# A change to a kernel

A Trainium2 kernel in raw Bass. Each change is traced through the code before it is run; then its result is given, and at the end why.

## The inputs

From the reference program:

~~~python
kernel_name = 'mk_adj_resnorm_d2_adj_r2_de5e19'
_drawn_inputs = setup_inputs
def setup_inputs(seed: int=0):
    np.random.seed(seed)
    _w = jnp.asarray
    def _rec_inputs():
        import jax
        import jax.numpy as jnp
        _gk = jax.random.key(seed)
        x = -9.806e-05 + 1 * jax.random.normal(jax.random.fold_in(_gk, 1), (2048, 64), jnp.float32)
        _a = jax.random.bernoulli(jax.random.fold_in(_gk, 2), 0.000976562, (2048, 2048))
        _af = _a.astype(jnp.float32)
        adj = _af
        return (x, adj)
    x, adj = _rec_inputs()
    def _L0_gnn_setup():
        import jax, jax.numpy as jnp
        import numpy as np
        N, D_IN, D_OUT = (4096, 64, 64)
        MAX_NEIGH = 100
        DECAY = 0.5
        key = jax.random.key(seed)
        k1, k2, k3, k4 = jax.random.split(key, 4)
        stdv = 1.0 / np.sqrt(D_OUT)
        inputs = {'input': jax.random.normal(k1, (N, D_IN), dtype=jnp.float32), 'adj': jax.random.randint(k2, (N, N), 0, 2).astype(jnp.float32), 'weight': jax.random.uniform(k3, (D_IN, D_OUT), minval=-stdv, maxval=stdv, dtype=jnp.float32), 'bias': jax.random.uniform(k4, (D_OUT,), minval=-stdv, maxval=stdv, dtype=jnp.float32)}
        return inputs
    _L0_gnn_all = _L0_gnn_setup()
    _L0_gnn_in = {k: v for k, v in _L0_gnn_all.items() if k in ('weight', 'bias')}
    del _L0_gnn_all
    def _L1_gnn_setup():
        import jax, jax.numpy as jnp
        import numpy as np
        N, D_IN, D_OUT = (8192, 64, 64)
        AVG_DEG = 32.0
        L2_EPS = 1e-12
        key = jax.random.key(seed)
        kx, ka, kw, kb = jax.random.split(key, 4)
        X = jax.random.normal(kx, (N, D_IN), dtype=jnp.float32)
        adj = (jax.random.uniform(ka, (N, N)) < AVG_DEG / N).astype(jnp.float32)
        bound = 1.0 / np.sqrt(2 * D_IN)
        W = jax.random.uniform(kw, (2 * D_IN, D_OUT), dtype=jnp.float32, minval=-bound, maxval=bound)
        b = jax.random.uniform(kb, (D_OUT,), dtype=jnp.float32, minval=-bound, maxval=bound)
        return {'X': X, 'adj': adj, 'W': W, 'b': b}
    _L1_gnn_all = _L1_gnn_setup()
    _L1_gnn_in = {k: v for k, v in _L1_gnn_all.items() if k in ('W', 'b')}
    del _L1_gnn_all
    return {'x': x, 'adj': adj, 'L0_gnn_weight': _L0_gnn_in['weight'], 'L0_gnn_bias': _L0_gnn_in['bias'], 'L1_gnn_W': _L1_gnn_in['W'], 'L1_gnn_b': _L1_gnn_in['b']}
def setup_inputs(seed=0):
    import zlib
    import numpy as np
    out = dict(_drawn_inputs(seed))
    spreads = {}
    factors = {'L1_gnn_b': 3.942}
    for name, (base, spread) in spreads.items():
        noise = np.random.default_rng([zlib.crc32(name.encode()), seed]).standard_normal(out[name].shape)
        drawn = base * np.exp(spread * noise) if base else spread * noise
        out[name] = jnp.asarray(drawn.astype(out[name].dtype))
    for name, factor in factors.items():
        out[name] = (out[name] * factor).astype(out[name].dtype)
    return out
~~~

## The kernel

This version passes the check below. Parts that the changes do not touch are left out, as marked.

~~~python
from contextlib import ExitStack
import concourse.bass as bass
from concourse import mybir
P = 128
N, D = 2048, 64
NB = N // P
PARTS = 3
PD = PARTS * D
CH = 512
RT = CH // P
Q = N // CH
QB = 4
RING = 7
TURNED = 4
PARAMS_AT = 5
GATES = (8, 10, 11)
FLIGHT = 2
WRING = 4
LAG = 3
BEHIND = 5
LEAD = 2
STEPS = 2 * NB
TICKS = STEPS + BEHIND
ENDS = (NB - 1 + LAG + LEAD, NB - 1 + LAG + LEAD + BEHIND + 1)
PT = NB // 2
XT0 = 6
SUP0 = 8
TS = 256
NEIGH = 100
EXP1 = 128
LN_EPS = 1e-5
SS_MIN = 1e-24
SUP_SCALE = 2.0 ** (127 - NEIGH)
BATCHES = ((0, 4), (4, 8), (8, 12), (12, 14), (14, 16))
LAST = (4,)
STORES = (0, 1, 2, 4, 3)
ALU = mybir.AluOpType
ACT = mybir.ActivationFunctionType
AX_X = mybir.AxisListType.X
# ... lines 40 to 42 left out
def build(nc, x, adj, w0, b0, w1, b1, out):
    with ExitStack() as ctx:
        def sb(name, shape, dt):
            return ctx.enter_context(nc.sbuf_tensor(name, shape, dt))
        def psum(name, shape, dt):
            return ctx.enter_context(nc.psum_tensor(name, shape, dt))
        def sem(name):
            return ctx.enter_context(nc.semaphore(name))
        stage = sb("stage", [P, RING, RT, QB * P], F32)
        adjT = sb("adjT", [P, Q, QB, RT, QB, P], BF16)
        nat = sb("nat", [P, TURNED, RT, QB * P], BF16)
        wts = sb("wts", [P, 2, WRING, CH], BF16)
        xs = sb("xs", [P, NB, D], F32)
        sup = sb("sup", [P, NB, PD], F32)
        x1 = sb("x1", [P, NB, D], F32)
        x1T = sb("x1T", [P, 2, 2, P], F32)
        u1 = sb("u1", [P, NB, D], F32)
        ysp = sb("ysp", [P, NB, PD + 2], F32)
        suffix = sb("suffix", [P, P], BF16)
        rest = sb("rest", [P, P], BF16)
        ident16 = sb("ident16", [P, P], BF16)
# ... lines 64 to 70 left out
        xT = t1[:, :, :].rearrange("p (k t) d -> p k (t d)", t=2)
# ... lines 72 to 82 left out
        acc = psum("acc", [P, 2 * RT, TS], F32)
        tmp = psum("tmp", [P, 2, CH], F32)
        cnt = psum("cnt", [P, 2, CH], F32)
        agg = [acc[:, 0:RT, :], cnt[:, :, :].rearrange("p b (h n) -> p (b h) n", h=2), acc[:, RT:2 * RT, :],
               tmp[:, :, :].rearrange("p b (h n) -> p (b h) n", h=2)]
        x_loaded = [sem(f"x_loaded{h}") for h in range(2)]
        w0_loaded = sem("w0_loaded")
        par_loaded = sem("par_loaded")
        adj_loaded = [sem(f"adj_loaded{i}") for i in range(RING)]
        adj_first = sem("adj_first")
        wd_zeroed = sem("wd_zeroed")
        zeroed = sem("zeroed")
        ident32_ready = sem("ident32_ready")
        consts = sem("consts")
        table_fed = sem("table_fed")
        eps_set = sem("eps_set")
        xT_done = sem("xT_done")
        xT_ready = sem("xT_ready")
        sup_done = sem("sup_done")
        sup_hi = sem("sup_hi")
        sup_left = sem("sup_left")
        sup_ready = sem("sup_ready")
        tmp_full = sem("tmp_full")
        tmp_read = [sem(f"tmp_read{i}") for i in range(2)]
        cnt_done = [sem(f"cnt_done{i}") for i in range(2)]
        w_ready = [sem(f"w_ready{i}") for i in range(2)]
        w_used = [sem(f"w_used{i}") for i in range(2)]
        acc_read = sem("acc_read")
        measured = sem("measured")
        rooted = sem("rooted")
        x1_ready = sem("x1_ready")
        y_hi = sem("y_hi")
        y_left = sem("y_left")
        y_ready = sem("y_ready")
        diag_ready = sem("diag_ready")
        nat_loaded = [sem(f"nat_loaded{k}") for k in range(TURNED)]
        turned = [sem(f"turned{k}") for k in range(TURNED)]
# ... lines 120 to 134 left out
        stored = sem("stored")
        def group_at(m):
            k, c = (m // 2, 0) if m % 2 == 0 else ((m - BEHIND) // 2, 1)
            return (2 * (k // (NB // 2)) + c, NB // 2 - 1 - k % (NB // 2)) if 0 <= k < NB else None
        units = sorted(((4 * j + BEHIND * c, 2 * (j // QB) + c, QB - 1 - j % QB) for j in range(2 * QB) for c in range(2)))
        units = [(q, k) for _, q, k in units]
        early_units, by_dma = units[:len(units) - TURNED], units[len(units) - TURNED:]
        def wait_adj(eng, u):
            eng.wait_ge(adj_loaded[u % RING], 16 * (u // RING + 1) + (16 if u % RING == 0 else 0))
        def turned_by_dma(m):
            q, bp = group_at(m)
            return (q, bp // 2) in by_dma
        fills = []
        for m in range(TICKS):
            if m == XT0:
                fills += [("xT", 0)]
            if m == SUP0:
# ... lines 152 to 160 left out
        number = {f: i for i, f in enumerate(fills)}
        def step(q, b):
            return (q // 2) * NB + NB - 1 - b
        def batch(k):
            return slice(*BATCHES[k])
        def size(k):
            return BATCHES[k][1] - BATCHES[k][0]
        def top(a):
            return a.bitcast(BF16)[:, :, 1::2]
        def rows(q):
            return slice(q * RT, q * RT + RT)
        x_v = x.rearrange("(t p) d -> p t d", p=P)
        out_v = out.rearrange("(t p) d -> p t d", p=P)
        adj_v = adj.rearrange("(c r p) (q n) -> c q p r n", r=RT, p=P, n=QB * P)
        block = ctx.enter_context(nc.Block())
        @block.sync
        def _(sp):
            def load_x(h):
                sp.dma_start(xs[:, h * PT:(h + 1) * PT, :], x_v[:, h * PT:(h + 1) * PT, :]).then_inc(x_loaded[h], 16)
            def load_part(h, landed):
                n = slice(h * 2 * P, (h + 1) * 2 * P)
                for r in range(2):
                    sp.dma_start(stage[:, 0, 2 * r:2 * r + 2, n],
                                 adj_v[0, QB - 1][:, 2 * r:2 * r + 2, n]).then_inc(landed, 16)
            load_x(1)
            load_part(1, adj_first)
            load_part(0, adj_loaded[0])
            for u in range(1, len(early_units)):
                q, k = early_units[u]
                if u == 2:
                    load_x(0)
                if u == PARAMS_AT:
                    sp.wait_ge(wd_zeroed, 2)
                    sp.dma_start(b0row[:, :], b0.partition_broadcast(P)).then_inc(par_loaded, 16)
                    sp.dma_start(b1row[:, :], b1.partition_broadcast(P)).then_inc(par_loaded, 16)
                    for h in range(2):
                        sp.dma_start(wd1[h * D:(h + 1) * D, h, 0, :], w1[D:2 * D, :]).then_inc(par_loaded, 16)
                        sp.dma_start(wd1[h * D:(h + 1) * D, h, 1, :], w1[0:D, :]).then_inc(par_loaded, 16)
                if u >= RING:
                    oq, ok = early_units[u - RING]
                    sp.wait_ge(tmp_full, number[("adj", oq, 2 * ok)] + 1)
                sp.dma_start(stage[:, u % RING, :, :], adj_v[q, k]).then_inc(adj_loaded[u % RING], 16)
            for i, (q, k) in enumerate(by_dma):
                sp.wait_ge(nat_loaded[i], 16)
                sp.dma_start_transpose(out=adjT[:, q, k, :, :, :].rearrange("p r b n -> p (r b) n"),
                                       in_=nat[:, i, :, :].rearrange("p r n -> p (r n)")).then_inc(turned[i], 16)
            for k in STORES:
                sp.wait_ge(out_ready[k], size(k))
                sp.dma_start(out_v[:, batch(k), :], xs[:, batch(k), :]).then_inc(stored, 16)
            sp.wait_ge(stored, 16 * len(BATCHES))
        @block.gpsimd
        def _(pool):
            nc.gpsimd.memset(ident32[:], 0.0).then_inc(zeroed, 1)
            nc.gpsimd.memset(ident16[:], 0.0).then_inc(zeroed, 1)
            nc.gpsimd.memset(suffix[:], -float(EXP1)).then_inc(zeroed, 1)
            nc.gpsimd.memset(rest[:], -float(EXP1)).then_inc(zeroed, 1)
            def select(t, op, fill, s=1):
                return nc.gpsimd.affine_select(out=t[:, :], in_=t[:, :], compare_op=op, fill=fill, base=0,
                                               pattern=[[-s, P]], channel_multiplier=s)
            pool.wait_ge(zeroed, 4)
            select(ident32, ALU.not_equal, 1.0).then_inc(ident32_ready, 1)
            select(ident16, ALU.not_equal, 1.0).then_inc(consts, 1)
            pool.wait_ge(consts, 1)
            select(suffix, ALU.is_ge, 0.0).then_inc(consts, 1)
            select(rest, ALU.is_ge, 0.0, -1).then_inc(consts, 1)
            pool.wait_ge(consts, 3)
            select(suffix, ALU.not_equal, float(EXP1 * NEIGH)).then_inc(consts, 1)
            select(rest, ALU.not_equal, -float(EXP1 * (NEIGH + 1))).then_inc(consts, 1)
            nc.gpsimd.memset(power[:, :], -0.5).then_inc(power_set, 1)
            pool.wait_ge(power_set, 1)
            nc.gpsimd.memset(ysp[:, :, PD:PD + 2], 1.0).then_inc(consts, 1)
            for i, (q, k) in enumerate(by_dma):
                if i < len(GATES):
                    wait_adj(pool, GATES[i])
                else:
                    pool.wait_ge(nat_loaded[i - FLIGHT], 16)
                nc.gpsimd.dma_start(nat[:, i, :, :], adj_v[q, k]).then_inc(nat_loaded[i], 16)
            for q in range(Q):
                pool.wait_ge(cnt_done[q % 2], min(step(q, RT * q) + 2, (q // 2 + 1) * NB))
                for b in range(RT * q, RT * q + RT):
                    d = adjT[:, q, b // QB, b % RT, b % QB, :]
                    nc.gpsimd.tensor_tensor(d, d, ident16[:, :], ALU.add).then_inc(diag_ready, 1)
            def norm_power(k):
                pool.wait_ge(clamped[k], 1)
                nc.gpsimd.tensor_tensor(small[:, 3, batch(k)], square[:, batch(k)], power[:, 0:size(k)],
                                        ALU.pow).then_inc(norm_ready[k], 1)
            def spread_power(k):
                pool.wait_ge(spread_ready[k], size(k) // 2)
                nc.gpsimd.tensor_scalar(small[:, 0, batch(k)], stats[:, 0, batch(k), 2], 1.0 / D, LN_EPS, ALU.mult,
                                        ALU.add).then_inc(variance_ready[k], 1)
                pool.wait_ge(variance_ready[k], 1)
                nc.gpsimd.tensor_tensor(small[:, 1, batch(k)], small[:, 0, batch(k)], power[:, 0:size(k)],
                                        ALU.pow).then_inc(root_ready[k], 1)
            norm_power(0)
            norm_power(1)
            spread_power(0)
            norm_power(2)
            spread_power(1)
            norm_power(3)
            spread_power(2)
            spread_power(3)
        @block.scalar
        def _(act):
            act.wait_ge(wd_zeroed, 2)
            for h in range(2):
                act.dma_start(wd0[h * D:(h + 1) * D, h, :], w0).then_inc(w0_loaded, 16)
            act.wait_ge(table_fed, 1)
            act.wait_ge(eps_set, 1)
            nc.scalar.activation(root[:, 0, 0:1], square[:, 0:1], ACT.Sqrt)
            act.wait_ge(xT_done, 1)
            nc.scalar.copy(xT[:, 4:8, :], acc[:, 2:4, :].rearrange("p a (b n) -> p (a b) n", n=P)).then_inc(xT_ready, 1)
            act.wait_ge(sup_done, 1)
            nc.scalar.activation(sup[:, PT:NB, 0:D], acc[:, 6:8, :].rearrange("p a (b d) -> p (a b) d", d=D),
                                 ACT.Copy, scale=SUP_SCALE).then_inc(sup_hi, 1)
            def spread_root0(q):
                act.wait_ge(measured, 2 * (q + 1))
                nc.scalar.activation(root[:, 0, rows(q)], stats[:, 0, rows(q), 2], ACT.Sqrt, bias=eps[:, 0:1],
                                     scale=4.0 / D).then_inc(rooted, 1)
            def weights(c, n):
                act.wait_ge(cnt_done[c], n + 1)
                if n >= WRING:
                    act.wait_ge(w_used[c], n - WRING + 1)
                nc.scalar.activation(wts[:, c, n % WRING, :].bitcast(I16), cnt[:, c, :], ACT.Relu).then_inc(w_ready[c], 1)
            def copy_x1T(q):
                n = number[("x1T", q)]
                act.wait_ge(tmp_full, n + 1)
                nc.scalar.copy(x1T[:, q % 2, :, :],
                               tmp[:, n % 2, 0:2 * P].rearrange("p (k n) -> p k n", k=2)).then_inc(tmp_read[n % 2], 1)
            def y_high(q):
                n = number[("yu", q)]
                act.wait_ge(tmp_full, n + 1)
                nc.scalar.copy(ysp[:, rows(q), 0:D],
                               tmp[:, n % 2, :].rearrange("p (t s d) -> p t s d", t=RT, s=2)[:, :, 0, :]).then_inc(y_hi, 1)
            for tick in range(TICKS):
                if tick < STEPS:
                    weights(0, tick)
                for q in range(2):
                    if tick == ENDS[q] + 1:
                        spread_root0(q)
                    if tick == ENDS[q] + 3:
                        copy_x1T(q)
                    if tick == ENDS[q] + 4:
                        y_high(q)
                if tick >= BEHIND:
                    weights(1, tick - BEHIND)
            spread_root0(2)
            copy_x1T(2)
            spread_root0(3)
            y_high(2)
            copy_x1T(3)
            y_high(3)
            def weigh_u(k):
                act.wait_ge(degree_ready[k], 1)
                for t in range(*BATCHES[k]):
                    nc.scalar.activation(u1[:, t, :], u1[:, t, :], ACT.Copy,
                                         scale=degree[:, t:t + 1]).then_inc(weighted[k], 1)
            def relu(k):
                act.wait_ge(z_ready[k], 1)
                nc.scalar.activation(t1[:, batch(k), :], t0[:, batch(k), :], ACT.Relu).then_inc(relued[k], 1)
            def shift_scale(k):
                act.wait_ge(shift_ready[k], 1)
                for t in range(*BATCHES[k]):
                    nc.scalar.activation(t2[:, t, :], t1[:, t, :], ACT.Identity, bias=small[:, 2, t:t + 1],
                                         scale=small[:, 3, t:t + 1]).then_inc(scaled[k], 1)
# ... lines 325 to 329 left out
            def norm_root(k):
                act.wait_ge(clamped[k], 1)
                nc.scalar.activation(root[:, 1, batch(k)], square[:, batch(k)], ACT.Sqrt).then_inc(root_ready[k], 1)
            def spread_root(k):
                act.wait_ge(variance_ready[k], 1)
                nc.scalar.activation(root[:, 0, batch(k)], small[:, 0, batch(k)], ACT.Sqrt).then_inc(root_ready[k], 1)
# ... lines 336 to 353 left out
        def _(dve):
            steps = [0]
            def link(ins):
                steps[0] += 1
                ins.then_inc(chain, 1)
                dve.wait_ge(chain, steps[0])
            def tmp_bank(f):
                n = number[f]
                dve.wait_ge(tmp_full, n + 1)
                return tmp[:, n % 2, :]
            def spread(v):
                return v.unsqueeze(2).to_broadcast([P, v.shape[1], D])
# ... lines 366 to 376 left out
            def finish_layer0(q, part):
                v = rows(q)
                c = q % 2
                if part == 0:
                    dve.wait_ge(w_used[c], (q // 2 + 1) * NB)
                    sums = acc[:, c * RT:(c + 1) * RT, 0:PD].rearrange("p t (k d) -> p t d k", k=PARTS)
                    nc.vector.reduce_sum(t0[:, v, :], sums, AX_X).then_inc(acc_read, 1)
                if part == 1:
                    dve.wait_ge(acc_read, q + 1)
                    link(nc.vector.tensor_tensor(t0[:, v, :], t0[:, v, :], xs[:, v, :], ALU.add))
                if part == 2:
                    for stat in measure(0, v, t0):
                        stat.then_inc(measured, 1)
                if part == 3:
                    dve.wait_ge(measured, 2 * (q + 1))
                    link(nc.vector.scalar_tensor_tensor(out=t2[:, v, :], in0=spread(stats[:, 0, v, 1]), scalar=-1.0,
                                                        in1=t0[:, v, :], op0=ALU.mult, op1=ALU.add))
                if part == 4:
                    dve.wait_ge(rooted, q + 1)
                    inverse_root(v)
                    nc.vector.tensor_tensor(x1[:, v, :], t2[:, v, :], spread(small[:, 1, v]),
                                            ALU.mult).then_inc(x1_ready, 1)
                if part == 6:
                    bank = tmp_bank(("yu", q)).rearrange("p (t s d) -> p t s d", t=RT, s=2)
                    dve.wait_ge(y_hi, q + 1)
                    nc.vector.tensor_tensor(ysp[:, v, D:2 * D], bank[:, :, 0, :], top(ysp[:, v, 0:D]),
                                            ALU.subtract).then_inc(y_left, 1)
                    nc.vector.tensor_tensor(u1[:, v, :], bank[:, :, 1, :],
                                            b1row[:, :].unsqueeze(1).to_broadcast([P, RT, D]),
                                            ALU.add).then_inc(tmp_read[number[("yu", q)] % 2], 1)
                if part == 7:
                    dve.wait_ge(y_left, q + 1)
                    nc.vector.tensor_tensor(ysp[:, v, 2 * D:3 * D], ysp[:, v, D:2 * D], top(ysp[:, v, D:2 * D]),
                                            ALU.subtract).then_inc(y_ready, 1)
            nc.vector.memset(square[:, 0:1], 1.0).then_inc(table_fed, 1)
            nc.vector.memset(eps[:, :], 4 * LN_EPS).then_inc(eps_set, 1)
            nc.vector.memset(wd0[:], 0.0).then_inc(wd_zeroed, 1)
            nc.vector.memset(wd1[:], 0.0).then_inc(wd_zeroed, 1)
            for m in range(TICKS):
                if m == 2:
                    dve.wait_ge(sup_hi, 1)
                    nc.vector.scalar_tensor_tensor(out=sup[:, PT:NB, D:2 * D],
                                                   in0=acc[:, 6:8, :].rearrange("p a (b d) -> p (a b) d", d=D),
                                                   scalar=SUP_SCALE, in1=top(sup[:, PT:NB, 0:D]),
                                                   op0=ALU.mult, op1=ALU.subtract).then_inc(sup_left, 1)
                if m == 3:
                    dve.wait_ge(sup_left, 1)
                    nc.vector.tensor_tensor(sup[:, PT:NB, 2 * D:3 * D], sup[:, PT:NB, D:2 * D], top(sup[:, PT:NB, D:2 * D]),
                                            ALU.subtract).then_inc(sup_ready, 1)
                if m == XT0:
                    bank = tmp_bank(("xT", 0))
                    nc.vector.tensor_copy(xT[:, 0:4, :], bank.rearrange("p (k n) -> p k n", k=4)).then_inc(
                        tmp_read[number[("xT", 0)] % 2], 1)
                if m == SUP0:
                    bank = tmp_bank(("sup", 0))
                    nc.vector.tensor_scalar(sup[:, 0:PT, 0:D], bank.rearrange("p (t d) -> p t d", t=PT), SUP_SCALE,
                                            None, ALU.mult).then_inc(tmp_read[number[("sup", 0)] % 2], 1)
                if m == SUP0 + 1:
                    dve.wait_ge(tmp_read[number[("sup", 0)] % 2], number[("sup", 0)] // 2 + 1)
                    nc.vector.tensor_tensor(sup[:, 0:PT, D:2 * D], sup[:, 0:PT, 0:D], top(sup[:, 0:PT, 0:D]),
                                            ALU.subtract).then_inc(sup_left, 1)
                if m == SUP0 + 2:
                    dve.wait_ge(sup_left, 2)
                    nc.vector.tensor_tensor(sup[:, 0:PT, 2 * D:3 * D], sup[:, 0:PT, D:2 * D], top(sup[:, 0:PT, D:2 * D]),
                                            ALU.subtract).then_inc(sup_ready, 1)
                if m == ENDS[0] - 1:
                    dve.wait_ge(par_loaded, 16 * 6)
                    dve.wait_ge(x_loaded[0], 16)
                    dve.wait_ge(x_loaded[1], 16)
                    link(nc.vector.tensor_tensor(xs[:, :, :], xs[:, :, :],
                                                 b0row[:, :].unsqueeze(1).to_broadcast([P, NB, D]), ALU.add))
                for q in (1, 0):
                    if ENDS[q] <= m < ENDS[q] + 8:
                        finish_layer0(q, m - ENDS[q])
                if group_at(m) and not turned_by_dma(m):
                    q, bp = group_at(m)
                    bank = tmp_bank(("adj", q, bp))
                    nc.vector.tensor_copy(adjT[:, q, bp // 2, :, bp % 2 * 2:bp % 2 * 2 + 2, :],
                                          bank.bitcast(BF16).rearrange("p (r k n) -> p r k n", r=RT, k=2)).then_inc(
                        tmp_read[number[("adj", q, bp)] % 2], 1)
            for q, part in ((2, 0), (2, 1), (2, 2), (2, 3), (2, 4), (3, 0), (3, 1), (3, 2), (3, 3), (3, 4), (2, 6), (2, 7),
# ... lines 458 to 464 left out
            def need(k, name):
                dve.wait_ge(chain, made[k, name])
            def sums(k):
                g, r = BATCHES[k][0] // RT, BATCHES[k][0] % RT
                return agg[g][:, r:r + size(k), :]
# ... lines 470 to 691 left out
        def _(pe):
            def tmp_bank(f):
                n = number[f]
                if n >= 2:
                    pe.wait_ge(tmp_read[n % 2], n // 2)
                return tmp[:, n % 2, :]
            def read(f):
                n = number[f]
                pe.wait_ge(tmp_read[n % 2], n // 2 + 1)
            def transpose_adj(m):
                q, bp = group_at(m)
                u = units.index((q, bp // 2))
                if u == 0 and bp % 2 == 1:
                    pe.wait_ge(adj_first, 32)
                elif u == 0:
                    pe.wait_ge(adj_loaded[0], 32)
                else:
                    wait_adj(pe, u)
                bank = tmp_bank(("adj", q, bp)).bitcast(BF16)
                halves = stage[:, u % RING, :, :].bitcast(BF16)
                for k in range(2):
                    for r in range(RT):
                        j0 = ((2 * bp + k) % QB) * P
                        last = nc.tensor.transpose(bank[:, (2 * r + k) * P:(2 * r + k + 1) * P],
                                                   halves[:, r, 2 * j0 + 1:2 * (j0 + P):2], ident16[:, :])
                last.then_inc(tmp_full, 1)
            def where(c, n):
                return 2 * (n // NB) + c, NB - 1 - n % NB
            def block_of(q, b):
                return adjT[:, q, b // QB, :, b % QB, :]
            def count(c, n):
                q, b = where(c, n)
                if n >= 1:
                    pe.wait_ge(w_ready[c], n)
                if (q, b // QB) in by_dma:
                    pe.wait_ge(turned[by_dma.index((q, b // QB))], 16)
                else:
                    read(("adj", q, b // 2))
                if b < NB - 1:
                    nc.tensor.matmul(cnt[:, c, :], rest[:, :], block_of(q, b + 1), start=False, stop=False,
                                     skip_group_check=True)
                nc.tensor.matmul(cnt[:, c, :], suffix[:, :], block_of(q, b), start=(b == NB - 1), stop=True,
                                 skip_group_check=True).then_inc(cnt_done[c], 1)
            def weigh(c, n):
                q, b = where(c, n)
                pe.wait_ge(w_ready[c], n + 1)
                if q < 2 and b in (NB - 1, PT - 1):
                    pe.wait_ge(sup_ready, 1 if b >= PT else 2)
                if b == NB - 1 and q >= 2:
                    pe.wait_ge(acc_read, q - 1)
                for r in range(RT):
                    last = nc.tensor.matmul(acc[:, c * RT + r, 0:PD], wts[:, c, n % WRING, r * P:(r + 1) * P],
                                            sup[:, b, :].bitcast(BF16)[:, 1::2], start=(b == NB - 1 and r % 2 == 0), stop=(b == 0),
                                            skip_group_check=True)
                last.then_inc(w_used[c], 1)
            def transpose_x1(q):
                bank = tmp_bank(("x1T", q))
                pe.wait_ge(x1_ready, q + 1)
                for k in range(2):
                    t = q * RT + 2 * k
                    last = nc.tensor.transpose(bank[:, k * P:(k + 1) * P],
                                               x1[:, t:t + 2, :].rearrange("p t d -> p (t d)"), ident32[:, :])
                last.then_inc(tmp_full, 1)
            def multiply_x1(q):
                pe.wait_ge(par_loaded, 16 * 6)
                bank = tmp_bank(("yu", q))
                read(("x1T", q))
                for k in range(2):
                    last = nc.tensor.matmul(bank[:, k * TS:(k + 1) * TS], x1T[:, q % 2, k, :],
                                            wd1[:, :, :, :].rearrange("p t s d -> p (t s d)"), start=True, stop=True)
                last.then_inc(tmp_full, 1)
            started = set()
            def aggregate(g, blocks, tiles=range(RT)):
                for r in tiles:
                    t = g * RT + r
                    for b in blocks:
                        first = (g, r // 2) not in started
                        started.add((g, r // 2))
                        last = nc.tensor.matmul(agg[g][:, r, 0:PD + 1], adjT[:, g, b // QB, r, b % QB, :],
                                                ysp[:, b, 0:PD + 1].bitcast(BF16)[:, 1::2], start=first, stop=(b == NB - 1),
                                                skip_group_check=True)
                return last
            def transpose_x(h, bank):
                pe.wait_ge(x_loaded[h], 16)
                for k in range(4):
                    t = h * PT + 2 * k
                    last = nc.tensor.transpose(bank(k), xs[:, t:t + 2, :].rearrange("p t d -> p (t d)"), ident32[:, :])
                return last
            def support(h, bank):
                for k in range(4):
                    last = nc.tensor.matmul(bank(k), xT[:, 4 * h + k, :], wd0[:, :, :].rearrange("p t d -> p (t d)"),
                                            start=True, stop=True)
                return last
            def quarter(bank):
                return lambda k: bank[:, k * P:(k + 1) * P]
            def acc_bank(t):
                return lambda k: acc[:, t + k // 2, (k % 2) * P:(k % 2 + 1) * P]
            pe.wait_ge(ident32_ready, 1)
            transpose_x(1, acc_bank(2)).then_inc(xT_done, 1)
            pe.wait_ge(consts, 1)
            transpose_adj(0)
            pe.wait_ge(w0_loaded, 32)
            pe.wait_ge(xT_ready, 1)
            support(1, acc_bank(6)).then_inc(sup_done, 1)
            pe.wait_ge(consts, 6)
            early = range(0, PT)
            third = range(PT, PT + RT)
            fourth = range(PT + RT, NB)
            for tick in range(TICKS):
                if tick < STEPS:
                    count(0, tick)
                if LAG <= tick < STEPS + LAG:
                    weigh(0, tick - LAG)
                m = tick + LEAD
                if m == XT0:
                    transpose_x(0, quarter(tmp_bank(("xT", 0)))).then_inc(tmp_full, 1)
                if m == SUP0:
                    bank = tmp_bank(("sup", 0))
                    read(("xT", 0))
                    support(0, quarter(bank)).then_inc(tmp_full, 1)
                for q in range(2):
                    if m == ENDS[q] + 5:
                        transpose_x1(q)
                    if m == ENDS[q] + 6:
                        multiply_x1(q)
                if m < TICKS and group_at(m) and not turned_by_dma(m):
                    transpose_adj(m)
                if tick >= BEHIND:
                    count(1, tick - BEHIND)
                if tick >= BEHIND + LAG:
                    weigh(1, tick - BEHIND - LAG)
                if tick == STEPS + LAG - 1:
                    pe.wait_ge(y_ready, 2)
                    pe.wait_ge(diag_ready, NB)
                if STEPS < tick < STEPS + LAG:
                    pe.wait_ge(y_ready, 2)
                    pe.wait_ge(diag_ready, PT)
                    pe.wait_ge(w_ready[0], STEPS)
                    aggregate(1, early, [tick - STEPS - 1])
                if tick >= STEPS + LAG:
                    pe.wait_ge(acc_read, 3)
                    aggregate(0, early, [tick - STEPS - LAG])
            for n in range(STEPS - LAG, STEPS):
                if n > STEPS - LAG:
                    aggregate(0, early, [n - STEPS + LAG + 1])
                weigh(1, n)
            transpose_x1(2)
            aggregate(1, early, [2])
            multiply_x1(2)
            aggregate(1, early, [3])
            pe.wait_ge(acc_read, 4)
            aggregate(2, early, [0, 1])
            transpose_x1(3)
            aggregate(2, early, [2])
            multiply_x1(3)
            pe.wait_ge(y_ready, 3)
            aggregate(0, third)
            aggregate(1, third)
            pe.wait_ge(y_ready, 4)
            aggregate(0, fourth).then_inc(agg_done, 1)
            aggregate(1, fourth).then_inc(agg_done, 1)
            aggregate(2, early, [3])
            aggregate(2, third)
            aggregate(2, fourth).then_inc(agg_done, 1)
            read(("x1T", 3))
            read(("yu", 3))
            aggregate(3, range(NB), range(0, 2)).then_inc(agg_done, 1)
            aggregate(3, range(NB), range(2, RT)).then_inc(agg_done, 1)
_INS = ['x', 'adj', 'L0_gnn_weight', 'L0_gnn_bias', 'L1_gnn_W', 'L1_gnn_b']
_OUTS = [((N, D), 'float32')]
def kernel(**inputs):
# ... lines 863 to 868 left out
    for name in _INS:
        a = _np.ascontiguousarray(inputs[name])
        arrays[f"in_{name}_dram"] = a
        args.append(nc.dram_tensor(f"in_{name}_dram", a.shape, _mybir.dt.from_np(a.dtype), kind="ExternalInput").ap())
    for i, (shape, dtype) in enumerate(_OUTS):
        dt = _mybir.dt.from_np(_np.dtype(dtype))
        args.append(nc.dram_tensor(f"out_{i}_dram", shape, dt, kind="ExternalOutput").ap())
# ... lines 876 to 879 left out
~~~

## The check

Each version is built for the chip and then run in the instruction-level simulator with its race detector on. The run must end, and the outputs must be finite and agree with the reference within bounds. A version can fail by a data race, a semaphore race, a deadlock, NaN or inf, wrong values, a read of memory that it has not written, or a refusal by the build. The simulator fills memory that was never written with NaN and refuses most reads of bytes that still belong to an earlier tile.

## Change 1, to the kernel above

~~~diff
--- before.py
+++ after.py
@@ -11,19 +11,20 @@
 Q = N // CH
 QB = 4
 RING = 7
-TURNED = 4
+TURNED = 6
 PARAMS_AT = 5
-GATES = (8, 10, 11)
+GATES = (7, 8, 9)
 FLIGHT = 2
 WRING = 4
 LAG = 3
-BEHIND = 5
+BEHIND = 3
 LEAD = 2
 STEPS = 2 * NB
 TICKS = STEPS + BEHIND
+ORDER = (0, 1, 2, 3, 5, 4) + tuple(range(6, TICKS))
 ENDS = (NB - 1 + LAG + LEAD, NB - 1 + LAG + LEAD + BEHIND + 1)
 PT = NB // 2
-XT0 = 6
+XT0 = 7
 SUP0 = 8
 TS = 256
 NEIGH = 100
@@ -53,11 +54,13 @@
         nat = sb("nat", [P, TURNED, RT, QB * P], BF16)
         wts = sb("wts", [P, 2, WRING, CH], BF16)
         xs = sb("xs", [P, NB, D], F32)
-        sup = sb("sup", [P, NB, PD], F32)
+        sup32 = sb("sup32", [P, PT, D], F32)
+        left32 = sb("left32", [P, NB, D], F32)
+        sup = sb("sup", [P, NB, PD], BF16)
         x1 = sb("x1", [P, NB, D], F32)
         x1T = sb("x1T", [P, 2, 2, P], F32)
         u1 = sb("u1", [P, NB, D], F32)
-        ysp = sb("ysp", [P, NB, PD + 2], F32)
+        ysp = sb("ysp", [P, NB, PD + 2], BF16)
         suffix = sb("suffix", [P, P], BF16)
         rest = sb("rest", [P, P], BF16)
         ident16 = sb("ident16", [P, P], BF16)
@@ -89,7 +92,7 @@
         w0_loaded = sem("w0_loaded")
         par_loaded = sem("par_loaded")
         adj_loaded = [sem(f"adj_loaded{i}") for i in range(RING)]
-        adj_first = sem("adj_first")
+        adj_first = [sem(f"adj_first{r}") for r in range(RT)]
         wd_zeroed = sem("wd_zeroed")
         zeroed = sem("zeroed")
         ident32_ready = sem("ident32_ready")
@@ -101,6 +104,7 @@
         sup_done = sem("sup_done")
         sup_hi = sem("sup_hi")
         sup_left = sem("sup_left")
+        sup_mid = sem("sup_mid")
         sup_ready = sem("sup_ready")
         tmp_full = sem("tmp_full")
         tmp_read = [sem(f"tmp_read{i}") for i in range(2)]
@@ -113,6 +117,7 @@
         x1_ready = sem("x1_ready")
         y_hi = sem("y_hi")
         y_left = sem("y_left")
+        y_mid = sem("y_mid")
         y_ready = sem("y_ready")
         diag_ready = sem("diag_ready")
         nat_loaded = [sem(f"nat_loaded{k}") for k in range(TURNED)]
@@ -140,12 +145,12 @@
         units = [(q, k) for _, q, k in units]
         early_units, by_dma = units[:len(units) - TURNED], units[len(units) - TURNED:]
         def wait_adj(eng, u):
-            eng.wait_ge(adj_loaded[u % RING], 16 * (u // RING + 1) + (16 if u % RING == 0 else 0))
+            eng.wait_ge(adj_loaded[u % RING], 16 * (u // RING + 1) - (16 if u % RING == 0 else 0))
         def turned_by_dma(m):
             q, bp = group_at(m)
             return (q, bp // 2) in by_dma
         fills = []
-        for m in range(TICKS):
+        for m in ORDER:
             if m == XT0:
                 fills += [("xT", 0)]
             if m == SUP0:
@@ -165,8 +170,6 @@
             return slice(*BATCHES[k])
         def size(k):
             return BATCHES[k][1] - BATCHES[k][0]
-        def top(a):
-            return a.bitcast(BF16)[:, :, 1::2]
         def rows(q):
             return slice(q * RT, q * RT + RT)
         x_v = x.rearrange("(t p) d -> p t d", p=P)
@@ -177,17 +180,12 @@
         def _(sp):
             def load_x(h):
                 sp.dma_start(xs[:, h * PT:(h + 1) * PT, :], x_v[:, h * PT:(h + 1) * PT, :]).then_inc(x_loaded[h], 16)
-            def load_part(h, landed):
-                n = slice(h * 2 * P, (h + 1) * 2 * P)
-                for r in range(2):
-                    sp.dma_start(stage[:, 0, 2 * r:2 * r + 2, n],
-                                 adj_v[0, QB - 1][:, 2 * r:2 * r + 2, n]).then_inc(landed, 16)
+            for r in range(RT):
+                sp.dma_start(stage[:, 0, r, :], adj_v[0, QB - 1][:, r, :]).then_inc(adj_first[r], 16)
             load_x(1)
-            load_part(1, adj_first)
-            load_part(0, adj_loaded[0])
             for u in range(1, len(early_units)):
                 q, k = early_units[u]
-                if u == 2:
+                if u == 3:
                     load_x(0)
                 if u == PARAMS_AT:
                     sp.wait_ge(wd_zeroed, 2)
@@ -218,8 +216,8 @@
                 return nc.gpsimd.affine_select(out=t[:, :], in_=t[:, :], compare_op=op, fill=fill, base=0,
                                                pattern=[[-s, P]], channel_multiplier=s)
             pool.wait_ge(zeroed, 4)
+            select(ident16, ALU.not_equal, 1.0).then_inc(consts, 1)
             select(ident32, ALU.not_equal, 1.0).then_inc(ident32_ready, 1)
-            select(ident16, ALU.not_equal, 1.0).then_inc(consts, 1)
             pool.wait_ge(consts, 1)
             select(suffix, ALU.is_ge, 0.0).then_inc(consts, 1)
             select(rest, ALU.is_ge, 0.0, -1).then_inc(consts, 1)
@@ -267,11 +265,16 @@
             act.wait_ge(table_fed, 1)
             act.wait_ge(eps_set, 1)
             nc.scalar.activation(root[:, 0, 0:1], square[:, 0:1], ACT.Sqrt)
-            act.wait_ge(xT_done, 1)
-            nc.scalar.copy(xT[:, 4:8, :], acc[:, 2:4, :].rearrange("p a (b n) -> p (a b) n", n=P)).then_inc(xT_ready, 1)
-            act.wait_ge(sup_done, 1)
-            nc.scalar.activation(sup[:, PT:NB, 0:D], acc[:, 6:8, :].rearrange("p a (b d) -> p (a b) d", d=D),
-                                 ACT.Copy, scale=SUP_SCALE).then_inc(sup_hi, 1)
+            def copy_xT():
+                act.wait_ge(xT_done, 1)
+                nc.scalar.copy(xT[:, 4:8, :], acc[:, 2:4, :].rearrange("p a (b n) -> p (a b) n", n=P)).then_inc(xT_ready, 1)
+            def sup_high():
+                act.wait_ge(sup_done, 1)
+                nc.scalar.activation(sup[:, PT:NB, 0:D], acc[:, 6:8, :].rearrange("p a (b d) -> p (a b) d", d=D),
+                                     ACT.Copy, scale=SUP_SCALE).then_inc(sup_hi, 1)
+            def sup_middle():
+                act.wait_ge(sup_left, 1)
+                nc.scalar.copy(sup[:, PT:NB, D:2 * D], left32[:, PT:NB, :]).then_inc(sup_mid, 1)
             def spread_root0(q):
                 act.wait_ge(measured, 2 * (q + 1))
                 nc.scalar.activation(root[:, 0, rows(q)], stats[:, 0, rows(q), 2], ACT.Sqrt, bias=eps[:, 0:1],
@@ -291,9 +294,26 @@
                 act.wait_ge(tmp_full, n + 1)
                 nc.scalar.copy(ysp[:, rows(q), 0:D],
                                tmp[:, n % 2, :].rearrange("p (t s d) -> p t s d", t=RT, s=2)[:, :, 0, :]).then_inc(y_hi, 1)
+            def y_middle(q):
+                act.wait_ge(y_left, q + 1)
+                nc.scalar.copy(ysp[:, rows(q), D:2 * D], left32[:, rows(q), :]).then_inc(y_mid, 1)
             for tick in range(TICKS):
+                if tick == BEHIND + 1:
+                    weights(1, tick - BEHIND)
                 if tick < STEPS:
                     weights(0, tick)
+                if tick == 0:
+                    copy_xT()
+                if tick == 1:
+                    sup_high()
+                if tick == 2:
+                    sup_middle()
+                if tick == SUP0 - 1:
+                    act.wait_ge(tmp_read[number[("sup", 0)] % 2], number[("sup", 0)] // 2 + 1)
+                    nc.scalar.copy(sup[:, 0:PT, 0:D], sup32[:, :, :]).then_inc(sup_hi, 1)
+                if tick == SUP0 + 1:
+                    act.wait_ge(sup_left, 2)
+                    nc.scalar.copy(sup[:, 0:PT, D:2 * D], left32[:, 0:PT, :]).then_inc(sup_mid, 1)
                 for q in range(2):
                     if tick == ENDS[q] + 1:
                         spread_root0(q)
@@ -301,14 +321,18 @@
                         copy_x1T(q)
                     if tick == ENDS[q] + 4:
                         y_high(q)
-                if tick >= BEHIND:
+                    if tick == ENDS[q] + 5:
+                        y_middle(q)
+                if tick >= BEHIND and tick != BEHIND + 1:
                     weights(1, tick - BEHIND)
             spread_root0(2)
             copy_x1T(2)
             spread_root0(3)
             y_high(2)
+            y_middle(2)
             copy_x1T(3)
             y_high(3)
+            y_middle(3)
             def weigh_u(k):
                 act.wait_ge(degree_ready[k], 1)
                 for t in range(*BATCHES[k]):
@@ -399,29 +423,29 @@
                 if part == 6:
                     bank = tmp_bank(("yu", q)).rearrange("p (t s d) -> p t s d", t=RT, s=2)
                     dve.wait_ge(y_hi, q + 1)
-                    nc.vector.tensor_tensor(ysp[:, v, D:2 * D], bank[:, :, 0, :], top(ysp[:, v, 0:D]),
+                    nc.vector.tensor_tensor(left32[:, v, :], bank[:, :, 0, :], ysp[:, v, 0:D],
                                             ALU.subtract).then_inc(y_left, 1)
                     nc.vector.tensor_tensor(u1[:, v, :], bank[:, :, 1, :],
                                             b1row[:, :].unsqueeze(1).to_broadcast([P, RT, D]),
                                             ALU.add).then_inc(tmp_read[number[("yu", q)] % 2], 1)
                 if part == 7:
-                    dve.wait_ge(y_left, q + 1)
-                    nc.vector.tensor_tensor(ysp[:, v, 2 * D:3 * D], ysp[:, v, D:2 * D], top(ysp[:, v, D:2 * D]),
+                    dve.wait_ge(y_mid, q + 1)
+                    nc.vector.tensor_tensor(ysp[:, v, 2 * D:3 * D], left32[:, v, :], ysp[:, v, D:2 * D],
                                             ALU.subtract).then_inc(y_ready, 1)
             nc.vector.memset(square[:, 0:1], 1.0).then_inc(table_fed, 1)
             nc.vector.memset(eps[:, :], 4 * LN_EPS).then_inc(eps_set, 1)
             nc.vector.memset(wd0[:], 0.0).then_inc(wd_zeroed, 1)
             nc.vector.memset(wd1[:], 0.0).then_inc(wd_zeroed, 1)
-            for m in range(TICKS):
-                if m == 2:
+            for m in ORDER:
+                if m == BEHIND + 2:
                     dve.wait_ge(sup_hi, 1)
-                    nc.vector.scalar_tensor_tensor(out=sup[:, PT:NB, D:2 * D],
+                    nc.vector.scalar_tensor_tensor(out=left32[:, PT:NB, :],
                                                    in0=acc[:, 6:8, :].rearrange("p a (b d) -> p (a b) d", d=D),
-                                                   scalar=SUP_SCALE, in1=top(sup[:, PT:NB, 0:D]),
+                                                   scalar=SUP_SCALE, in1=sup[:, PT:NB, 0:D],
                                                    op0=ALU.mult, op1=ALU.subtract).then_inc(sup_left, 1)
-                if m == 3:
-                    dve.wait_ge(sup_left, 1)
-                    nc.vector.tensor_tensor(sup[:, PT:NB, 2 * D:3 * D], sup[:, PT:NB, D:2 * D], top(sup[:, PT:NB, D:2 * D]),
+                if m == BEHIND + 1:
+                    dve.wait_ge(sup_mid, 1)
+                    nc.vector.tensor_tensor(sup[:, PT:NB, 2 * D:3 * D], left32[:, PT:NB, :], sup[:, PT:NB, D:2 * D],
                                             ALU.subtract).then_inc(sup_ready, 1)
                 if m == XT0:
                     bank = tmp_bank(("xT", 0))
@@ -429,15 +453,15 @@
                         tmp_read[number[("xT", 0)] % 2], 1)
                 if m == SUP0:
                     bank = tmp_bank(("sup", 0))
-                    nc.vector.tensor_scalar(sup[:, 0:PT, 0:D], bank.rearrange("p (t d) -> p t d", t=PT), SUP_SCALE,
+                    nc.vector.tensor_scalar(sup32[:, :, :], bank.rearrange("p (t d) -> p t d", t=PT), SUP_SCALE,
                                             None, ALU.mult).then_inc(tmp_read[number[("sup", 0)] % 2], 1)
-                if m == SUP0 + 1:
-                    dve.wait_ge(tmp_read[number[("sup", 0)] % 2], number[("sup", 0)] // 2 + 1)
-                    nc.vector.tensor_tensor(sup[:, 0:PT, D:2 * D], sup[:, 0:PT, 0:D], top(sup[:, 0:PT, 0:D]),
+                if m == SUP0 + 2:
+                    dve.wait_ge(sup_hi, 2)
+                    nc.vector.tensor_tensor(left32[:, 0:PT, :], sup32[:, :, :], sup[:, 0:PT, 0:D],
                                             ALU.subtract).then_inc(sup_left, 1)
-                if m == SUP0 + 2:
-                    dve.wait_ge(sup_left, 2)
-                    nc.vector.tensor_tensor(sup[:, 0:PT, 2 * D:3 * D], sup[:, 0:PT, D:2 * D], top(sup[:, 0:PT, D:2 * D]),
+                if m == SUP0 + 4:
+                    dve.wait_ge(sup_mid, 2)
+                    nc.vector.tensor_tensor(sup[:, 0:PT, 2 * D:3 * D], left32[:, 0:PT, :], sup[:, 0:PT, D:2 * D],
                                             ALU.subtract).then_inc(sup_ready, 1)
                 if m == ENDS[0] - 1:
                     dve.wait_ge(par_loaded, 16 * 6)
@@ -445,7 +469,7 @@
                     dve.wait_ge(x_loaded[1], 16)
                     link(nc.vector.tensor_tensor(xs[:, :, :], xs[:, :, :],
                                                  b0row[:, :].unsqueeze(1).to_broadcast([P, NB, D]), ALU.add))
-                for q in (1, 0):
+                for q in (0, 1):
                     if ENDS[q] <= m < ENDS[q] + 8:
                         finish_layer0(q, m - ENDS[q])
                 if group_at(m) and not turned_by_dma(m):
@@ -701,12 +725,7 @@
             def transpose_adj(m):
                 q, bp = group_at(m)
                 u = units.index((q, bp // 2))
-                if u == 0 and bp % 2 == 1:
-                    pe.wait_ge(adj_first, 32)
-                elif u == 0:
-                    pe.wait_ge(adj_loaded[0], 32)
-                else:
-                    wait_adj(pe, u)
+                wait_adj(pe, u)
                 bank = tmp_bank(("adj", q, bp)).bitcast(BF16)
                 halves = stage[:, u % RING, :, :].bitcast(BF16)
                 for k in range(2):
@@ -715,6 +734,18 @@
                         last = nc.tensor.transpose(bank[:, (2 * r + k) * P:(2 * r + k + 1) * P],
                                                    halves[:, r, 2 * j0 + 1:2 * (j0 + P):2], ident16[:, :])
                 last.then_inc(tmp_full, 1)
+            def transpose_first():
+                banks = [tmp_bank(("adj", 0, NB // 2 - 1 - i)).bitcast(BF16) for i in range(2)]
+                halves = stage[:, 0, :, :].bitcast(BF16)
+                for r in range(RT):
+                    pe.wait_ge(adj_first[r], 16)
+                    for i in range(2):
+                        for k in range(2):
+                            j0 = (2 * (1 - i) + k) * P
+                            last = nc.tensor.transpose(banks[i][:, (2 * r + k) * P:(2 * r + k + 1) * P],
+                                                       halves[:, r, 2 * j0 + 1:2 * (j0 + P):2], ident16[:, :])
+                        if r == RT - 1:
+                            last.then_inc(tmp_full, 1)
             def where(c, n):
                 return 2 * (n // NB) + c, NB - 1 - n % NB
             def block_of(q, b):
@@ -741,7 +772,7 @@
                     pe.wait_ge(acc_read, q - 1)
                 for r in range(RT):
                     last = nc.tensor.matmul(acc[:, c * RT + r, 0:PD], wts[:, c, n % WRING, r * P:(r + 1) * P],
-                                            sup[:, b, :].bitcast(BF16)[:, 1::2], start=(b == NB - 1 and r % 2 == 0), stop=(b == 0),
+                                            sup[:, b, :], start=(b == NB - 1 and r % 2 == 0), stop=(b == 0),
                                             skip_group_check=True)
                 last.then_inc(w_used[c], 1)
             def transpose_x1(q):
@@ -767,8 +798,8 @@
                     for b in blocks:
                         first = (g, r // 2) not in started
                         started.add((g, r // 2))
-                        last = nc.tensor.matmul(agg[g][:, r, 0:PD + 1], adjT[:, g, b // QB, r, b % QB, :],
-                                                ysp[:, b, 0:PD + 1].bitcast(BF16)[:, 1::2], start=first, stop=(b == NB - 1),
+                        last = nc.tensor.matmul(agg[g][:, r, 0:PD + 2], adjT[:, g, b // QB, r, b % QB, :],
+                                                ysp[:, b, 0:PD + 2], start=first, stop=(b == NB - 1),
                                                 skip_group_check=True)
                 return last
             def transpose_x(h, bank):
@@ -786,21 +817,38 @@
                 return lambda k: bank[:, k * P:(k + 1) * P]
             def acc_bank(t):
                 return lambda k: acc[:, t + k // 2, (k % 2) * P:(k % 2 + 1) * P]
-            pe.wait_ge(ident32_ready, 1)
-            transpose_x(1, acc_bank(2)).then_inc(xT_done, 1)
             pe.wait_ge(consts, 1)
-            transpose_adj(0)
-            pe.wait_ge(w0_loaded, 32)
-            pe.wait_ge(xT_ready, 1)
-            support(1, acc_bank(6)).then_inc(sup_done, 1)
+            transpose_first()
             pe.wait_ge(consts, 6)
             early = range(0, PT)
             third = range(PT, PT + RT)
             fourth = range(PT + RT, NB)
-            for tick in range(TICKS):
+            def turn_adj(m):
+                if m < TICKS and group_at(m) and not turned_by_dma(m):
+                    transpose_adj(m)
+            for n in range(BEHIND):
+                count(0, n)
+                if n == 0:
+                    pe.wait_ge(ident32_ready, 1)
+                    transpose_x(1, acc_bank(2)).then_inc(xT_done, 1)
+                if n == 1:
+                    pe.wait_ge(w0_loaded, 32)
+                    pe.wait_ge(xT_ready, 1)
+                    support(1, acc_bank(6)).then_inc(sup_done, 1)
+            turn_adj(BEHIND)
+            count(0, BEHIND)
+            count(1, 0)
+            turn_adj(BEHIND + 2)
+            count(1, 1)
+            turn_adj(BEHIND + 1)
+            weigh(0, 0)
+            count(0, BEHIND + 1)
+            weigh(0, 1)
+            turn_adj(BEHIND + 3)
+            for tick in range(BEHIND + 2, TICKS):
                 if tick < STEPS:
                     count(0, tick)
-                if LAG <= tick < STEPS + LAG:
+                if tick < STEPS + LAG:
                     weigh(0, tick - LAG)
                 m = tick + LEAD
                 if m == XT0:
@@ -814,10 +862,8 @@
                         transpose_x1(q)
                     if m == ENDS[q] + 6:
                         multiply_x1(q)
-                if m < TICKS and group_at(m) and not turned_by_dma(m):
-                    transpose_adj(m)
-                if tick >= BEHIND:
-                    count(1, tick - BEHIND)
+                turn_adj(m)
+                count(1, tick - BEHIND)
                 if tick >= BEHIND + LAG:
                     weigh(1, tick - BEHIND - LAG)
                 if tick == STEPS + LAG - 1:
@@ -828,21 +874,20 @@
                     pe.wait_ge(diag_ready, PT)
                     pe.wait_ge(w_ready[0], STEPS)
                     aggregate(1, early, [tick - STEPS - 1])
-                if tick >= STEPS + LAG:
-                    pe.wait_ge(acc_read, 3)
-                    aggregate(0, early, [tick - STEPS - LAG])
             for n in range(STEPS - LAG, STEPS):
                 if n > STEPS - LAG:
-                    aggregate(0, early, [n - STEPS + LAG + 1])
+                    aggregate(1, early, [n - STEPS + LAG + 1])
                 weigh(1, n)
+            pe.wait_ge(acc_read, 3)
+            aggregate(0, early, [0, 1])
             transpose_x1(2)
-            aggregate(1, early, [2])
+            aggregate(0, early, [2])
             multiply_x1(2)
-            aggregate(1, early, [3])
+            aggregate(0, early, [3])
             pe.wait_ge(acc_read, 4)
-            aggregate(2, early, [0, 1])
+            aggregate(2, early, [0, 1, 2])
             transpose_x1(3)
-            aggregate(2, early, [2])
+            aggregate(2, early, [3])
             multiply_x1(3)
             pe.wait_ge(y_ready, 3)
             aggregate(0, third)
@@ -850,7 +895,6 @@
             pe.wait_ge(y_ready, 4)
             aggregate(0, fourth).then_inc(agg_done, 1)
             aggregate(1, fourth).then_inc(agg_done, 1)
-            aggregate(2, early, [3])
             aggregate(2, third)
             aggregate(2, fourth).then_inc(agg_done, 1)
             read(("x1T", 3))
~~~

### Trace

1. Hunks in order.
- Constants: `TURNED` 6, `GATES` (7, 8, 9), `BEHIND` 3 (so `TICKS` = 35, `ENDS` = (20, 24)), new `ORDER`, `XT0` 7.
- `sup` and `ysp` become BF16; `sup32` and `left32` are new.
- `adj_first` becomes four semaphores; `sup_mid` and `y_mid` are new.
- `wait_adj` subtracts 16 in ring slot 0; `fills` follows `ORDER`.
- Sync: the first unit loads in four row pieces; `load_x(0)` moves to u == 3.
- Pool: the `ident16` and `ident32` selects swap.
- Scalar: xT and sup copies move into ticks, with new middle copies and `weights(1, 1)` first at tick 4.
- Vector: residuals go through `left32`, and the finish order is (0, 1).
- PE: `transpose_first`, a hand-written prologue, BF16 operands, `PD + 2` columns, and a reordered aggregation tail over `acc` and `cnt`.

2. Fill numbering. `group_at` with `BEHIND` 3 gives m=0 (0,7), m=2 (0,6), m=3 (1,7), m=5 (1,6), m=4 (0,5), m=6 (0,4). These are fills 0 to 5; then xT is 6, adj m=7 is 7, sup is 8. The PE issues `transpose_first` (0, 1), `turn_adj(3)`, `turn_adj(5)`, `turn_adj(4)`, `turn_adj(6)`. The orders agree. Part of the `fills` body is left out.

3. Loads. Sorted units give ten early ones, u = 0..9, and six by DMA in groups 2 and 3. Slot 0 of `adj_loaded` is first incremented by u=7, and `wait_adj` asks 16*2-16 = 16. For u=8 and u=9 it asks 32, which the second load into slots 1 and 2 provides. Refills wait for `tmp_full` 2, 4 and 6: fills 1, 3 and 5, each the last read of the old unit. `transpose_first` waits for each `adj_first[r]` at 16 before row r. Closed.

4. Can the prologue deadlock? `count(0, 1)` needs `w_ready[0]` 1, which Scalar tick 0 gives before `copy_xT`. `support` needs `xT_ready`, given next. Scalar tick 2 runs `weights(0, 2)`, then `sup_middle` waits for `sup_left` 1. Vector reaches that at m=5 after fills 0, 1 and 2, and fill 2 is issued after `count(0, 2)`. `sup_mid` then releases m=4 after fill 3, and `sup_ready` reaches 1 before `weigh(0, 0)`. `count(0, 4)` reads fill 4, transposed before `weigh(0, 0)`. Scalar tick 4 finds `cnt_done[1]` at 2 from `count(1, 1)`. No cycle.

5. Second half of sup. Scalar tick 7 waits for `tmp_read[0]` 5, the Vector increment for fill 8. Vector m=10 waits for `sup_hi` 2, Scalar tick 9 waits for `sup_left` 2, Vector m=12 waits for `sup_mid` 2. `weigh(0, 8)`, at PE tick 11, waits for `sup_ready` 2. Every same-engine read of `sup32` or `left32` is behind a wait through Scalar. The Trainium skill warns that Vector's drain alone does not make a same-engine read-after-write safe; those waits do.

6. `left32` reuse. Part 6 for q=0 is at m=26 and overwrites rows read at m=12. The m=12 subtraction increments `sup_ready`, which `weigh(0, 8)` awaits; `w_used[0]` 16, awaited in part 0, follows. Ordered.

7. Layer-0 ticks. Vector m=24 does q=0 part 4 (needs `rooted` 1, Scalar tick 21), then q=1 part 0 (needs `w_used[1]` 16, PE tick 21). `weigh(1, 16)` at PE tick 22 waits for `acc_read` 2, which this supplies. Scalar tick 25 waits in `y_middle(0)` for part 6 at m=26, whose fill comes from PE tick 24. The chain progresses. `measure` and `inverse_root` are left out.

8. Operands and space. BF16 `sup` (192 columns) and `ysp` (194 columns) match the BF16 stationary operand; 194 fp32 columns fit a 256-column tile. Pool writes the two ones columns before `consts` 6. `nat` grows 8192 bytes, `sup32` and `left32` add 6144, and `sup` and `ysp` shrink 12352, a net 1984 bytes. The total cannot be formed from the printed allocations.

9. Tail on the `cnt` banks. `agg[1]` is `cnt[:, :, :].rearrange("p b (h n) -> p (b h) n", h=2)`: tiles 0 and 1 are in `cnt[:, 0]`, tiles 2 and 3 in `cnt[:, 1]`. Ticks 33 and 34 aggregate tiles 0 and 1 after `w_ready[0]` 32, so bank 0 is free. Are tiles 2 and 3 equally protected?

10. PE tick 34 issues `weigh(0, 31)`, `count(1, 31)` into `cnt[:, 1]`, `weigh(1, 28)`, then waits for y and diag and aggregates tile 1. The loop follows: n=29 runs `weigh(1, 29)`, which waits for `w_ready[1]` 30. At n=30, `aggregate(1, early, [n - STEPS + LAG + 1])` has tile 30-32+3+1 = 2. It writes `cnt[:, 1]`, with `start` true because (1, 1) is not in `started`. Scalar's last reader of that bank is `weights(1, 31)` at tick 34, raising `w_ready[1]` to 32.

11. Does another wait order them? `count(1, 31)` awaited only `w_ready[1]` 31. `weigh(1, 30)`, after the aggregate, awaits 31; `weigh(1, 31)` awaits 32, after tile 3 as well. `y_ready` 2 reaches back to Scalar tick 29 through `y_middle(1)`. `diag_ready` 16 rests on `cnt_done` values up to 25 on one chain and 21 on the other. None covers Scalar tick 34. The old code put aggregation of group 0 in this loop and tiles 2 and 3 of group 1 after `weigh(1, 31)`; the move lost that cover.

12. Consequence. The aggregate can overwrite counts still being read. The Trainium skill states that a TensorE write and a ScalarE read in one bank and quadrant collide, and that the hardware does not arbitrate. Tile 1's matmuls and two weigh groups probably give Scalar time, so values may survive, but time is no ordering.

13. The rest of the tail: `aggregate(0, ...)` follows `acc_read` 3 and `aggregate(2, ...)` follows `acc_read` 4, so those banks are covered. The prologue, residual and ring changes close. The fault expected first is the unordered pair on `cnt[:, 1]`, Scalar's read in `weights(1, 31)` against the PE's write of group 1 tile 2, which the race detector should report.

Verdict before the run: it fails with a data race (chance of passing: 8 in 100).

### Result

The version failed with a data race.

~~~text
PsumBankConflict: PSUM bank conflict (core 0): Activation READ(cnt) and the earlier PE WRITE(cnt) both use PSUM bank 7, partitions 0-31, and nothing orders them: the earlier instruction is PE instruction #577 and engine Activation is only synchronized with PE instructions through #556.
Prior Instruction I-1665 :  PE Matmult out=[dt.float32@cnt_set+512:[[1024, 128], [1, 194]]] in=[dt.bfloat16@ysp_set+776:[[3104, 128], [1, 194]], dt.bfloat16@adjT_set+11264:[[32768, 128], [1, 128]]] start_tensor_calc=False stop_tensor_calc=False tile_size=(128, 128) tile_position=(0, 0) 
Current Instruction I-399 : ACT Activation wait:S[w_used1]>=28 out=[dt.int16@wts_set+3584:[[4096, 128], [1, 512]]] in=[dt.float32@cnt_set+512:[[1024, 128], [1, 512]], 0, 1, 0] func=ActivationFunctionType.Relu  update:S[w_ready1]++1
~~~

## Trying a fix

Steps 10 and 11 found it: the message's `cnt_set+512` is `cnt[:, 1]`, bank 7. PE #577 is a group 1 aggregate matmul there; the Activation, held by `w_used1>=28`, is `weights(1, 31)`. The repair needs `w_ready[1]` at `STEPS` before tiles 2 and 3.

~~~diff
--- before.py
+++ after.py
@@ -877,4 +877,5 @@
             for n in range(STEPS - LAG, STEPS):
                 if n > STEPS - LAG:
+                    pe.wait_ge(w_ready[1], STEPS)
                     aggregate(1, early, [n - STEPS + LAG + 1])
                 weigh(1, n)
~~~

The 32nd `w_ready[1]` increment follows Scalar's last read of `cnt[:, 1]`, so both tiles come after it. It cannot deadlock there: `weights(1, 31)` needs `cnt_done[1]` 32 and `w_used[1]` 28, both supplied by PE work through tick 34. No space is added. The main risk is a fault in the rest of the reordered tail, or in left-out Vector code, that the stop concealed; the printed `acc_read` and `tmp_read` waits cover the other banks. Chance of passing: 86 in 100.

The patched version passed the check.

The pass confirms that the added wait orders the pair in the simulator; it was not run on a chip. It cures the fault; the second wait, at n = 31, adds nothing. It gives up `weigh(1, 30)` running before `w_ready[1]` 32. After `weigh(1, 31)` would be another place for both tiles. The forecast's "the printed `acc_read` and `tmp_read` waits cover the other banks" leaves out `cnt[:, 0]`, which `w_ready[0]` covers.

## Why change 1 failed

The rule comes from the message and the Trainium skill's PSUM page: two engines may not use the same PSUM bank and quadrant unordered. In the first kernel the loop aggregated group 0, in the `acc` banks, and `aggregate(1, early, [2])` followed `weigh(1, 31)`, whose wait protected it.

On a chip. The hardware does not arbitrate, so an overlap gives wrong data and `PSUM_COLLISION`, and an earlier PE write replaces counts not yet read. Not run on a chip.

The trace in hindsight. The forecast was right, by the right cause. Step 10 decided it, computing tile 2 and naming `weights(1, 31)` as the unfinished reader. Step 11 shut the other routes, through `y_ready` and `diag_ready`.

Step 12's "probably give Scalar time" was a guess; the message lists the PE write as the earlier access, already at block 4 of tile 2.

Steps 2 and 7 touch left-out lines (the `fills` body, `measure`, `inverse_root`), and step 8 could not form the space total. The patched version keeps all of that code, so its pass settles those doubts for the build and the simulator only.

To carry over. When matmuls that reuse a PSUM bank are moved ahead of another PE call, check whether that call held the wait for the bank's last reader or writer on another engine, and compare the awaited count with that access's own increment.
